# A change to a kernel

A Trainium2 kernel in raw Bass. Each change is traced through the code before it is run; then its result is given, and at the end why.

## The inputs

From the reference program:

~~~python
kernel_name = 'mk_gnn_ffn_d2_gnn_r16_6e0166'
~~~

The reference program's inputs, by name, type and shape:

~~~text
x: float32 [6250, 256]
src: int32 [100000]
dst: int32 [100000]
edge_attr_64: float32 [100000, 64]
edge_weight: float32 [100000]
L0_gnn_w_self: float32 [256, 256]
L0_gnn_w_neigh: float32 [256, 256]
L0_ffn_sW1: float32 [256, 256]
L0_ffn_sb1: float32 [256]
L0_ffn_sW2: float32 [256, 128]
L0_ffn_sb2: float32 [128]
L0_ffn_sW3: float32 [128, 256]
L0_ffn_sb3: float32 [256]
L0_ffn_eW1: float32 [4, 256, 128]
L0_ffn_eb1: float32 [4, 128]
L0_ffn_eW2: float32 [4, 128, 64]
L0_ffn_eb2: float32 [4, 64]
L0_ffn_eW3: float32 [4, 64, 256]
L0_ffn_eb3: float32 [4, 256]
L0_ffn_gW: float32 [256, 4]
L0_ffn_gb: float32 [4]
L1_gnn_u: float32 [64, 128]
L1_gnn_W1: float32 [448, 512]
L1_gnn_b1: float32 [512]
L1_gnn_W2: float32 [512, 256]
L1_gnn_b2: float32 [256]
L1_ffn_Wg: float32 [8, 256]
L1_ffn_bg: float32 [8]
L1_ffn_W1: float32 [8, 1024, 256]
L1_ffn_b1: float32 [8, 1024]
L1_ffn_W2: float32 [8, 256, 1024]
L1_ffn_b2: float32 [8, 256]
~~~

## The kernel

This version passes the check below. Parts that the changes do not touch are left out, as marked.

~~~python
import concourse.bass as bass
from concourse import mybir
from contextlib import ExitStack
import itertools
import math
P = 128
D = 256
N = 6250
NT = -(-N // P)
NP = NT * P
G = 7
NG = NT // G
# ... lines 13 to 17 left out
NB = NT + 1
# ... lines 19 to 30 left out
NI4 = -(-(-(-E // (P * RUN)) + NT - 1) // STEP4) * STEP4
# ... lines 32 to 41 left out
ITEMS4 = tuple((c1 - c0) // RUN + NT - 1 for c0, c1 in SEGMENTS)
# ... lines 43 to 46 left out
assert COUNT_ITS * SLOTS + 1 == NT + 1
assert COUNT_ITS * SLOTS + NT + 1 - SLOTS <= FIRST
NRANK = RANKS * (UNTIL - FIRST) // 8
assert NRANK >= NT + 1
# ... lines 51 to 54 left out
NX = 8
HX = 1024
# ... lines 57 to 92 left out
    def add(self, instruction):
        self.n += 1
        instruction.then_inc(self.sem, 1)
    def sync(self):
        self.engine.wait_ge(self.sem, self.base + self.n)
def wide(v, n):
    return v.unsqueeze(2).to_broadcast([P, v.shape[1], n])
# ... lines 100 to 112 left out
def build(nc, a, out):
# ... lines 114 to 122 left out
    with ctx:
# ... lines 124 to 129 left out
        psum = ctx.enter_context(nc.psum_tensor("psum", [P, 8, 512], f32))
# ... lines 131 to 134 left out
        xr = sb("xr", [P, NT, D])
        rstd = sb("rstd", [P, NT])
        nmr = sb("nmr", [P, NT])
# ... lines 138 to 141 left out
        arena = sb("arena", [P, ARENA])
# ... lines 143 to 175 left out
        def top_two(own, gt, g1, rev, n, k0=0, k1=G):
            t = slice(k0, k1)
            for v, o, eq, sc, key, src in (("v1", "o1", "eq", "sc", "k1", "g"), ("v2", "o2", "eq2", "sc2", "k2", "g2")):
# ... lines 179 to 185 left out
                own.add(nc.vector.tensor_tensor(gt[sc][:, t, :], gt[eq][:, t, :], rev[:, 0:n].unsqueeze(1).to_broadcast([P, k1 - k0, n]), ALU.mult))
# ... lines 187 to 191 left out
        def two_weights(own, g1, k0=0, k1=G):
# ... lines 193 to 200 left out
        if True:
# ... lines 202 to 236 left out
            ddif = sb("ddif", [P, NT], f32, ph)
            geq = sb("geq", [P, IJ, NT], f32, ph)
            prod = sb("prod", [P, IJ, NT], f32, ph)
# ... lines 240 to 270 left out
            with nc.Block() as block:
                @block.sync
                def _(sp):
# ... lines 274 to 291 left out
                    sp.dma_start(item_d.unsqueeze(0), row4_i[:, :, :]).then_inc(s_rst, 16)
# ... lines 293 to 351 left out
                def _(act):
# ... lines 353 to 376 left out
                    act.dma_start(xd_d[NX * CAP:NX * CAP + SPARE * P, :].rearrange("(r p) d -> p r d", p=P),
                                  zero[:, :].unsqueeze(1).to_broadcast([P, SPARE, ED])).then_inc(s_xdz, 16)
# ... lines 379 to 410 left out
                def _(dve):
# ... lines 412 to 431 left out
                    nc.vector.tensor_tensor(below[:, :, :], ends_f[:, :].unsqueeze(2).to_broadcast([EQ, 2 * EJ, NB]),
                                            thr[0:EQ, :].unsqueeze(1).to_broadcast([EQ, 2 * EJ, NB]), ALU.is_lt).then_inc(s_cum, 1)
                    for g in range(NG):
# ... lines 435 to 445 left out
                        if g == 3:
# ... lines 447 to 451 left out
                            nc.vector.scalar_tensor_tensor(it_src[:, :], src_p, float(NT), src_t, ALU.mult, ALU.add).then_inc(s_ec, 1)
# ... lines 453 to 477 left out
                    def item_tables(first, end):
# ... lines 479 to 481 left out
                        own.add(nc.vector.tensor_tensor(geq[:, :, :], iend[:, 0:NT].unsqueeze(1).to_broadcast([P, IJ, NT]),
                                                        item_f[:, :].unsqueeze(2).to_broadcast([P, IJ, NT]), ALU.is_le))
# ... lines 484 to 487 left out
                        own.add(nc.vector.tensor_tensor(ddif[:, :], dif[:, 1:NB], dif[:, 0:NT], ALU.subtract))
                        own.sync()
                        own.add(nc.vector.tensor_tensor(prod[:, :, :], geq[:, :, :],
                                                        ddif[:, :].unsqueeze(1).to_broadcast([P, IJ, NT]), ALU.mult))
# ... lines 492 to 500 left out
                    own.add(nc.vector.tensor_tensor(upto[:, :, :], item_f[:, :].unsqueeze(2).to_broadcast([P, IJ, NB]),
                                                    c0_i[:, 0:NB].unsqueeze(1).to_broadcast([P, IJ, NB]), ALU.subtract))
# ... lines 503 to 507 left out
                    own.add(nc.vector.tensor_tensor(upto[:, :, :], upto[:, :, :], ni[:, :].unsqueeze(1).to_broadcast([P, IJ, NB]), ALU.min))
# ... lines 509 to 536 left out
                    def onehots(i, u, run):
                        dve.wait_ge(s_mm, i + 1)
                        nc.vector.scalar_tensor_tensor(
                            hot[:, u, :, :], iota_p.unsqueeze(1).to_broadcast([P, RUN, P]), tile_b0[:, ds(i, 1)],
                            dst_c[:, ds((run - 1) * RUN, RUN)].unsqueeze(2).to_broadcast([P, RUN, P]), ALU.add, ALU.is_equal).then_inc(s_hot, 1)
# ... lines 542 to 615 left out
                def _(pe):
# ... lines 617 to 630 left out
                    for j in range(IJ):
                        nc.tensor.matmul(psum[:, 7, j * P:(j + 1) * P], tab[:, 0, j:j + 1].to_broadcast([P, P]), ident[:, :], start=True, stop=True)
# ... lines 633 to 671 left out
        s_hc5 = sem("l1_hidden")
# ... lines 673 to 679 left out
        gate_room = Room(arena, ARENA - (NT + 2) * NX, ARENA)
        logit2 = sb("logit2", [P, NT, NX], f32, gate_room)
        fgc = sb("fgc", [P, 2, NX], f32, gate_room)
        ph3 = Room(arena, NC + PARTS * SC * ER, ARENA - (NT + 2) * NX)
        if True:
# ... lines 685 to 698 left out
            xs = sb("xs", [P, G, D], f32, ph3)
            yr = sb("yr", [P, G, D], f32, ph3)
            tT = sb("tT", [P, 4, 4, P], f32, ph3)
            ss = sb("ss", [P, G], f32, ph3)
            nrm = sb("nrm", [P, G], f32, ph3)
            rn = sb("rn", [P, G], f32, ph3)
            ln = {n: sb("ln_" + n, s, f32, ph3) for n, s in
                  (("stats", [P, G, 6]), ("mv", [P, G, 2]), ("sd", [P, G]), ("rstd", [P, G]), ("nmr", [P, G]))}
            yT = sb("yT", [P, 2, G * P], f32, ph3)
            h2 = sb("h2", [P, 3, G * P], f32, ph3)
            fg = h2[:, 0, 0:2 * NX].rearrange("p (c e) -> p c e", c=2)
            rev_i = h2[:, 1, 0:8].bitcast(i32)
            gt = {n: sb("gt_" + n, [P, G, 4], f32, ph3) for n in ("l", "e", "g", "eq", "sc", "o1", "g2", "sc2", "o2")}
            gt["eq2"] = gt["eq"]
            g1 = {n: sb("g1_" + n, [P, G], f32, ph3) for n in ("m", "s", "r", "v1", "k1", "v2", "k2", "d", "x", "t", "w1", "w2")}
            cf = sb("cf", [P, G, 5], f32, ph3)
            cfT = sb("cfT", [5, G * P], f32, ph3)
            gw1 = sb("gw1", [P, 2, 4, P], f32, ph3)
            def nth(c, g):
                return len(CHAINS) * g + c
            def tiles_to(c, g):
                return G * g + c * len(CHAINS[0])
            def span(c):
                return slice(CHAINS[c][0], CHAINS[c][-1] + 1)
            def columns(c):
                return slice(CHAINS[c][0] * P, (CHAINS[c][-1] + 1) * P)
            def tile_of(c, bank, i):
                return psum[:, 4 * c + bank + i // 2, i % 2 * D:(i % 2 + 1) * D]
            def gate_part(c):
                return psum[:, 4 * c, 0:len(CHAINS[c]) * NX]
            gate_sums = psum[:, 3, 0:NX]
            aggT = sums[0:EA + 1, :, :]
            twice = sums[0:2 * EA, :, :]
            rows4 = spare[:, 0:STEP4 * RUN * ER].rearrange("p (u c f) -> p u c f", u=STEP4, c=RUN)
            tables = spare[:, STEP4 * RUN * ER:STEP4 * RUN * ER + 3 * NL].rearrange("p (n i) -> p n i", n=3)
            items4, tile_bi, tile_b = tables[0:2, 0, :].bitcast(i32), tables[:, 1, :].bitcast(i32), tables[:, 2, :]
            degrees = spare[0:NB, STEP4 * RUN * ER + 3 * NL:STEP4 * RUN * ER + 3 * NL + P]
            hot4 = h1[:, :, :].rearrange("p m n -> p (m n)")[:, 0:RING * RUN * P].rearrange("p (u c n) -> p u c n", u=RING, c=RUN)
            iota4 = psum[:, RING - 1, 0:P]
            def bank4(u):
                return u % RING if u % RING < RING - 1 else u % RING - HALF4
            def freed4(u):
                return u + 1 + HALF4 if bank4(u) == RING - 1 - HALF4 else u + 1
            LANDED = tuple(tuple(sum(16 * EACH for b in range(c1 // EACH) if b % TURNS == turn) for turn in range(TURNS)) for c0, c1 in SEGMENTS)
            weights = Room(arena, 0, ARENA)
            fw2 = sb("fw2", [P, NX, HX // P, D], f32, weights)
            fb1 = sb("fb1", [P, NX, HX // P], f32, weights)
            ph6 = Room(arena, weights.at, ARENA - (NT + 2) * NX)
            run0 = sb("run0", [P, NX], f32, ph6)
            run6 = sb("run6", [P, NX], f32, ph6)
            gw1e = spare[0:2 * EA, 3 * G * ED + D:3 * G * ED + D + 4 * P].rearrange("p (m n) -> p m n", m=4)
            u0 = sb("u0", [P, 1], f32, ph6)
            gb1 = sb("gb1", [P, 4], f32, ph6)
            hbias = sb("hbias", [P, 4], f32, ph6)
            gw2 = sb("gw2", [P, 4, D + NX], f32, ph6)
            gb2 = spare[:, 3 * G * ED:3 * G * ED + D]
            gb2c = sb("gb2c", [P, 2], f32, ph6)
            fbg = spare[:, 3 * G * ED + D + 4 * P + 0 * NX:3 * G * ED + D + 4 * P + 1 * NX]
            rev5 = spare[:, 3 * G * ED + D + 4 * P + 1 * NX:3 * G * ED + D + 4 * P + 2 * NX]
            rev5_i = spare[:, 3 * G * ED + D + 4 * P + 2 * NX:3 * G * ED + D + 4 * P + 3 * NX].bitcast(i32)
            spread = sb("spread", [P, G, P], f32, ph6)
            xs6 = spare[:, 0:3 * G * ED].rearrange("p (u k d) -> p u k d", u=3, k=G)
            token = sb("token", [P, NT], i32, ph6)
# ... lines 762 to 768 stand in the diff
            both6 = sb("both6", [P, G, NX], f32, ph6)
            cnt6 = sb("cnt6", [P, NX], f32, ph6)
            bas6 = sb("bas6", [P, NX], f32, ph6)
            pos6 = sb("pos6", [P, G, NX], f32, ph6)
            sel6 = sb("sel6", [P, 2, G, NX], f32, ph6)
            pl6 = sb("pl6", [P, 2, G], f32, ph6)
            id6 = sb("id6", [P, 3, 2, G], i32, ph6)
            run_i = sb("run_i", [P, NX], i32, ph6)
            g5 = {n: sb("g5_" + n, [P, G], f32, ph6) for n in ("v1", "k1", "v2", "k2", "d", "x", "t", "w1", "w2")}
            off_i = sb("off_i", [1, NTAB], i32, ph6)
            part_i = spare[:, 3 * G * ED + D + 4 * P + 3 * NX:3 * G * ED + D + 4 * P + 4 * NX].bitcast(i32)
            s_c5 = sem("l1_constants")
            s_lgp = sem("gate_parts_in_psum")
            s_lge = sem("gate_parts_moved")
            s_own4 = sem("later_vector_own")
            s_one = sem("l1_onehot_ready")
            s_prd = sem("l1_products")
            s_add = sem("l1_added")
            s_row4 = [sem(f"l1_rows_loaded{u}") for u in range(STEP4)]
            s_deg = sem("l1_degrees_in_psum")
            s_deg_in = sem("l1_degrees_moved")
            s_w3 = sem("weights")
            s_own3 = sem("l0_vector_own")
            s_c3 = sem("l0_constants")
            s_xs = sem("l0_normalised")
            s_t1 = sem("l0_transposed")
            s_t1c = sem("l0_columns")
            s_gnn = sem("l0_gnn_products")
            s_ss = sem("l0_squares")
            s_nrm = sem("l0_norms")
            s_v3 = sem("l0_variance")
            s_sd3 = sem("l0_deviation")
            s_ln3 = sem("l0_rstd")
            s_y = sem("l0_ffn_rows")
            s_t2 = sem("l0_ffn_transposed")
            s_yT = sem("l0_ffn_columns")
            s_lg = sem("l0_logits")
            s_mx = sem("l0_shifted")
            s_ex = sem("l0_exponentials")
            s_df = sem("l0_gate_gap")
            s_ex2 = sem("l0_gate_ratio")
            s_cf = sem("l0_coefficients")
            s_h1 = sem("l0_hidden1_products")
            s_h1c = sem("l0_hidden1")
            s_h2 = sem("l0_hidden2_products")
            s_h2c = sem("l0_hidden2")
            s_cT = sem("l0_coefficients_transposed")
            s_cTc = sem("l0_coefficient_columns")
            s_gbr = sem("l0_gates_spread")
            s_h2g = sem("l0_hidden2_gated")
            s_y3 = sem("l0_ffn_products")
            s_x2 = sem("l0_rows_done")
            s_hxo = [sem(f"l1_part_out{c}") for c in range(len(CHAINS))]
            with nc.Block() as block:
                @block.sync
                def _(sp):
                    attr = a["attr"].rearrange("(p c) f -> p c f", p=P)
                    for dst, src in (
                        (gw1[:, :, :, :], a["g_W1"][0:D, :].rearrange("(c p) (m n) -> p c m n", p=P, n=P)),
                        (w_self[:, :, :], a["w_self"].rearrange("(c p) n -> p c n", p=P)),
                        (w_neigh[:, :, :], a["w_neigh"].rearrange("(c p) n -> p c n", p=P)),
                        (w1[:, :, 0:2, :], a["sW1"].rearrange("(c p) (m n) -> p c m n", p=P, n=P)),
                        (w2s[:, :, :], a["sW2"].rearrange("(c p) n -> p c n", p=P)),
# ... lines 832 to 835 left out
                        (b3[4:5, :], a["sb3"].unsqueeze(0)),
                        (gw[:, :, :], a["gW"].rearrange("(c p) n -> p c n", p=P)),
                        (fg[:, :, :], a["f_Wg"].rearrange("(c p) e -> p c e", p=P)),
                        (gb[:, :], a["gb"].unsqueeze(0)),
                        (b1[:, 0:2], a["sb1"].rearrange("(m p) -> p m", p=P)),
                        (b1[:, 2:6], a["eb1"].rearrange("e p -> p e")),
                        (b2[:, 0:1], a["sb2"].unsqueeze(1)),
# ... lines 843 to 856 left out
                    with nc.allow_non_contiguous_dma(reason="a few hundred biases"):
                        for dst, src in (
                            (gw1e[0:EA, :, :], a["g_W1"][D:D + EA, :].rearrange("p (m n) -> p m n", n=P)),
                            (gw1e[EA:2 * EA, :, :], a["g_W1"][D:D + EA, :].rearrange("p (m n) -> p m n", n=P)),
                            (gw1u, a["g_W1"][D + EA:D + EA + P, :].rearrange("p (m n) -> p m n", n=P)),
                            (u0[:, :], a["g_u"][0, :].unsqueeze(1)),
                            (gb1[:, :], a["g_b1"].rearrange("(m p) -> p m", p=P)),
                            (gw2[:, :, 0:D], a["g_W2"].rearrange("(m p) n -> p m n", p=P)),
                            (gw2T[:, 0:2, :], a["g_W2T"][0:P, :].rearrange("p (h n) -> p h n", h=2)),
                            (gw2T[:, 2:4, :], a["g_W2T"][P:D, :].rearrange("p (h n) -> p h n", h=2)),
                            (gb2[:, :], a["g_b2"].partition_broadcast(P)),
                            (gb2c[:, :], a["g_b2"].rearrange("(c p) -> p c", p=P)),
# ... lines 869 to 873 left out
                    sp.dma_start(degrees_d.unsqueeze(0), aggT[EA:EA + 1, :, :]).then_inc(s_deg_in, 16)
# ... lines 875 to 878 left out
                def _(pool):
# ... lines 880 to 906 left out
                    for g in range(NG):
                        x = xr[:, g * G:(g + 1) * G, :]
                        pool.tensor_tensor(x, x, gb2[:, :].unsqueeze(1).to_broadcast([P, G, D]), ALU.add).then_inc(s_c5, 1)
                @block.scalar
                def _(act):
# ... lines 912 to 1009 left out
                    act.wait_ge(s_t1, NT)
# ... lines 1011 to 1035 left out
                def _(pe):
# ... lines 1037 to 1132 left out
                    def part(c, g):
# ... lines 1134 to 1149 left out
                        for i, k in enumerate(CHAINS[c]):
                            for j in range(2):
                                last = nc.tensor.matmul(gate_part(c)[:, i * NX:(i + 1) * NX], yT[:, j, k * P:(k + 1) * P], fgc[:, j, :],
# ... lines 1153 to 1194 left out
                def _(dve):
# ... lines 1196 to 1288 left out
                    def gate_rows2(c, g):
                        dve.wait_ge(s_lgp, nth(c, g) + 2)
                        nc.vector.tensor_tensor(logit2[:, tiles(c, g), :], gate_part(c).rearrange("p (k e) -> p k e", e=NX),
# ... lines 1292 to 1294 left out
                    nc.vector.scalar_tensor_tensor(fgc[:, :, :], gate_sums.unsqueeze(1).to_broadcast([P, 2, NX]), -1.0 / D, fg[:, :, :],
# ... lines 1296 to 1342 left out
                    dve.wait_ge(s_t1, NT)
# ... lines 1344 to 1348 left out
                    def onehots(it, u):
                        dve.wait_ge(s_row4[u], it * 16 + 16)
                        dve.wait_ge(s_prd, STEP4 - RING + it * STEP4 + u + 1)
                        nc.vector.scalar_tensor_tensor(
                            hot4[:, u % RING, :, :], iota4.unsqueeze(1).to_broadcast([P, RUN, P]), tile_b[:, ds(it * STEP4 + u, 1)],
                            rows4[:, u, :, EA + 1:EA + 2].bitcast(i32).to_broadcast([P, RUN, P]), ALU.add, ALU.is_equal).then_inc(s_one, 1)
                    for u in range(HALF4):
                        onehots(0, u)
                    def add(it, u, tile):
                        dve.wait_ge(s_prd, STEP4 + it * STEP4 + u + 1)
                        dve.wait_ge(s_add, RING + it * STEP4 + u)
                        there = aggT[:, ds(tile, 1), :].squeeze(1)
                        nc.vector.tensor_tensor(there, there, psum[0:EA + 1, bank4(u), 0:P], ALU.add).then_inc(s_add, 1)
# ... lines 1362 to 1390 left out
        if True:
# ... lines 1392 to 1415 left out
            flat = h5[:, :, :].rearrange("p m n -> p (m n)")
# ... lines 1417 to 1445 left out
            s_u5 = sem("l1_global_product")
            s_hadd = sem("l1_parts_added")
# ... lines 1448 to 1450 left out
            s_gl6 = sem("moe_first_terms")
            s_df6 = sem("moe_gate_gap")
            s_ex6 = sem("moe_gate_ratio")
            with nc.Block() as block:
                @block.sync
                def _(sp):
                    for g in range(1, NG):
                        sp.dma_start(twice[EA:2 * EA, g * G:(g + 1) * G, :], twice[0:EA, g * G:(g + 1) * G, :]).then_inc(s_deg_in, 16)
                    def second_weights(e):
                        sp.dma_start(fw2[:, e, :, :], a["f_W2"][e].rearrange("(m p) n -> p m n", p=P)).then_inc(s_w7, 16)
# ... lines 1461 to 1486 left out
                    sp.wait_ge(s_o5, NT)
                    for u in range(2):
                        load_wide(u, u)
                    sp.wait_ge(s_x3, NT)
                    sp.dma_start(out["y"][(NT - G) * P:NP, :].rearrange("(t p) d -> p t d", p=P), xr[:, NT - G:NT, :]).then_inc(s_sum, 16)
# ... lines 1492 to 1527 left out
                def _(pool):
                    pool.iota(rev5_i[:, :], pattern=[[-1, NX]], base=NX, channel_multiplier=0).then_inc(s_c5, 1)
                    pool.iota(run_i[:, :], pattern=[[CAP, NX]], base=-1, channel_multiplier=0).then_inc(s_c5, 1)
                    pool.iota(token[:, :], pattern=[[P, NT]], base=0, channel_multiplier=1).then_inc(s_c5, 1)
# ... lines 1532 to 1605 left out
                def _(act):
# ... lines 1607 to 1615 left out
                    def hidden(g):
                        for q in range(8):
                            m, (c0, c1) = q % 4, HALVES[q // 4]
                            act.wait_ge(s_hadd, g * 8 + q + 1)
                            nc.scalar.activation(h5[:, m, c0:c1], h5[:, m, c0:c1], ACT.Relu,
                                                 bias=hbias[:, m:m + 1]).then_inc(s_hc5, 1)
# ... lines 1622 to 1634 left out
                    hidden(0)
                    act.wait_ge(s_t5, PHASES * 2 + 4)
                    node_rows(2)
                    for g in range(1, NG):
                        deviation(ln6, g - 1, s_v6, s_sd6)
                        gate_rows(g - 1)
                        hidden(g)
                        ratio(g - 1)
                        if g + 2 < NG:
                            act.wait_ge(s_t5, PHASES * 2 + (g + 1) * 2 + 2)
                            node_rows(g + 2)
                    deviation(ln6, NG - 1, s_v6, s_sd6)
                    gate_rows(NG - 1)
                    act.wait_ge(s_w7, 16 * (NX + 2))
                    act.wait_ge(s_tab, FIRST_TABLE)
                    act.wait_ge(s_sum, 16 * STORED)
                    act.sem_inc(s_yb, 1)
                    def wide_relu(j, e, m):
                        act.wait_ge(s_const, 1)
                        act.wait_ge(s_m1, j * M + m + 2)
                        for i in range(2):
                            nc.scalar.activation(wide_hT[:, m + i, :], psum[:, 1 + m // 2, i * W:(i + 1) * W], ACT.Relu,
                                                 bias=fb1[:, ds(e, 1), m + i]).then_inc(s_hta, 1)
                    def wide_weigh(j, u, e):
                        act.wait_ge(s_meta, j + 1)
                        for h in range(2):
                            act.wait_ge(s_const, 1)
                            act.wait_ge(s_yb, j * 2 + h + 2)
                            nc.scalar.activation(wide_y[:, u, h, :], wide_y[:, u, h, :], ACT.Copy,
                                                 scale=wide_meta[:, u, h, ds(e + 1, 1)]).then_inc(s_yw, 1)
                    def wide_block(j, u):
                        e = act.value_load(etab[0:1, ds(j, 1)], min_val=0, max_val=NX - 1)
                        wide_relu(j, e, 0)
                        if isinstance(j, int) and j == 0:
                            ratio(NG - 1)
                        wide_relu(j, e, 4)
                        wide_weigh(j, u, e)
                    for u in range(2):
                        wide_block(u, u)
                    with act.Fori(1, NFIRST // 2) as it:
                        for u in range(2):
                            wide_block(it * 2 + u, u)
                    act.wait_ge(s_tab, TABLES)
                    with act.Fori(NFIRST // 2, NWIDE // 2) as it:
                        for u in range(2):
                            wide_block(it * 2 + u, u)
                    def narrow(j, u):
                        e = act.value_load(etab[0:1, ds(j + NARROW, 1)], min_val=0, max_val=NX - 1)
                        for m in (0, 4):
                            act.wait_ge(s_const, 1)
                            act.wait_ge(s_m1, j * M + m + 2 + M * NWIDE)
                            for i in range(2):
                                nc.scalar.activation(hT[:, m + i, :], psum[:, 1 + m // 2, i * P:(i + 1) * P], ACT.Relu,
                                                     bias=fb1[:, ds(e, 1), m + i]).then_inc(s_hta, 1)
                        act.wait_ge(s_yb, j + 2 + ADDED)
                        act.wait_ge(s_const, 1)
                        act.wait_ge(s_meta, j + 1 + TURNED)
                        nc.scalar.activation(yb[:, u, :], yb[:, u, :], ACT.Copy, scale=meta[:, u, ds(e + 1, 1)]).then_inc(s_yw, 1)
                    with act.Fori(0, NBLK // 2) as it:
                        for u in range(2):
                            narrow(it * 2 + u, u)
                    narrow(NBLK - 1, 0)
                @block.tensor
# ... lines 1698 to 1711 stand in the diff
                            nc.tensor.matmul(psum[0:2 * EA, n, 0:c1 - c0], ones[:, 0:2 * EA], spread[:, c0 // P:c1 // P, :].rearrange("p k n -> p (k n)"),
                                             start=True, stop=True).then_inc(s_t5, 1)
                    def hidden(g):
                        pe.wait_ge(s_tc5, PHASES * 2 + g * 2 + 2)
                        pe.wait_ge(s_x3, g * G)
                        for q in range(8):
                            m, (c0, c1) = q % 4, HALVES[q // 4]
                            if q >= 4 and q % 2 == 0:
                                pe.wait_ge(s_hadd, g * 8 + q - 2)
                            low = EA * (q % 2) if g else 0
                            mean = twice[low:low + EA, ds(g * G + c0 // P, (c1 - c0) // P), :].rearrange("p k n -> p (k n)")
                            nc.tensor.matmul(psum[:, 4 + q % 4, 0:c1 - c0], gw1e[low:low + EA, m, :], mean, start=True, stop=True).then_inc(s_h5, 1)
                    def counts(g):
                        bank = 7 if g == NG - 1 else 3
                        pe.wait_ge(s_n7, g + 1)
                        nc.tensor.matmul(psum[:, bank, 0:NX], ones[:, :], cnt6[:, :], start=True, stop=True)
                        nc.tensor.matmul(psum[:, bank, NX:2 * NX], upper[:, :], cnt6[:, :], start=True, stop=True).then_inc(s_o7, 1)
                    def node(g, k):
                        if k in (0, 4):
                            pe.wait_ge(s_hc5, PHASES * 4 + g * 8 + k + 4)
                        if k == 0:
                            pe.wait_ge(s_hadd, g * 8 + 8)
                        if k >= 4:
                            pe.wait_ge(s_x3, g * G + k - 3)
# ... lines 1736 to 1745 stand in the diff
                        hidden(g)
                        if g + 1 < NG:
                            reciprocals(g + 1)
                        for k in range(G):
                            if k == 4:
                                counts(g - 1)
                            node(g, k)
                    pe.wait_ge(s_tab, FIRST_TABLE)
                    def expert(j):
                        return pe.value_load(etab[0:1, ds(j, 1)], min_val=0, max_val=NX - 1)
                    def wide_transpose(j, u, n):
                        pe.wait_ge(s_in[u], n)
                        if not isinstance(j, int):
                            pe.wait_ge(s_xc, j)
                        for c in range(2):
                            for h in range(2):
                                last = nc.tensor.transpose(psum[:, 0, c * W + h * P:c * W + (h + 1) * P],
                                                           wide_x[:, u, h, c * P:(c + 1) * P], ident[:, :])
                        last.then_inc(s_xt, 1)
                    wide_transpose(0, 0, 32)
                    pe.wait_ge(s_w7, 16 * (NX + 2))
                    pe.wait_ge(s_pl7, NG - 1)
                    def wide_block(j, u, n):
                        e = expert(j)
                        pe.wait_ge(s_xc, j + 1)
                        for m in range(M):
                            for c in range(2):
                                last = nc.tensor.matmul(psum[:, 1 + m // 2, m % 2 * W:(m % 2 + 1) * W],
                                                        wide_w[:, u, c, m * P:(m + 1) * P], wide_xT[:, c, :],
                                                        start=c == 0, stop=c == 1)
                            last.then_inc(s_m1, 1)
                        wide_transpose(j + 1, 1 - u, n)
                        if isinstance(j, int) and j == 0:
                            counts(NG - 1)
                        for h in range(2):
                            for m in range(M):
                                if h == 0 and m % 2 == 0:
                                    pe.wait_ge((s_hta, s_htd)[m // 2 % 2], j * (M // 2) + m // 4 * 2 + 2)
                                if h == 0 and m == 0:
                                    pe.wait_ge(s_yb, j * 2 + 1)
                                last = nc.tensor.matmul(psum[:, 5 + h, 0:D], wide_hT[:, m, h * P:(h + 1) * P],
                                                        fw2[:, ds(e, 1), m, :].squeeze(1), start=m == 0, stop=m == M - 1)
                            last.then_inc(s_m2, 1)
                    for u in range(2):
                        wide_block(u, u, 32 + u * 32)
                    with pe.Fori(1, NFIRST // 2) as it:
                        for u in range(2):
                            wide_block(it * 2 + u, u, it * 32 + 32 + u * 32)
                    pe.wait_ge(s_tab, TABLES)
                    with pe.Fori(NFIRST // 2, NWIDE // 2) as it:
                        for u in range(2):
                            wide_block(it * 2 + u, u, it * 32 + 32 + u * 32)
                    def transpose_x(j, u, n):
                        pe.wait_ge(s_in[u], n + LOADED)
                        pe.wait_ge(s_xc, j + TURNED)
                        for c in range(2):
                            last = nc.tensor.transpose(psum[:, 0, c * P:(c + 1) * P], xb[:, u, c * P:(c + 1) * P], ident[:, :])
                        last.then_inc(s_xt, 1)
                    def hidden(j, u, n):
                        pe.wait_ge(s_xc, j + 1 + TURNED)
                        pe.wait_ge(s_wn[u], n)
                        for m in range(M):
                            for c in range(2):
                                last = nc.tensor.matmul(psum[:, 1 + m // 2, m % 2 * P:(m % 2 + 1) * P],
                                                        wide_w[:, u, c, m * P:(m + 1) * P], xbT[:, u, c, :], start=c == 0, stop=c == 1)
                            last.then_inc(s_m1, 1)
                    def rows(j, u, e):
                        for m in range(M):
                            if m % 2 == 0:
                                pe.wait_ge((s_hta, s_htd)[m // 2 % 2], j * (M // 2) + m // 4 * 2 + 2 + HALF_M)
                            if m == 0:
                                pe.wait_ge(s_yb, j + ADDED)
                            last = nc.tensor.matmul(psum[:, 5 + u, 0:D], hT[:, m, :], fw2[:, ds(e, 1), m, :].squeeze(1), start=m == 0, stop=m == M - 1)
                        last.then_inc(s_m2, 1)
                    transpose_x(0, 0, 16)
                    with pe.Fori(0, NBLK // 2) as it:
                        for u in range(2):
                            j = it * 2 + u
                            now = expert(j + NARROW)
                            hidden(j, u, it * 16 + 16)
                            transpose_x(j + 1, 1 - u, it * 16 + 16 + u * 16)
                            rows(j, u, now)
                    now = expert(NBLK - 1 + NARROW)
                    hidden(NBLK - 1, 0, NBLK // 2 * 16 + 16)
                    rows(NBLK - 1, 0, now)
                @block.vector
                def _(dve):
                    own = Chain(dve, s_own5)
                    dve.wait_ge(s_c5, NG + 6)
                    own.add(nc.vector.tensor_copy(rev5[:, :], rev5_i[:, :]))
# ... lines 1836 to 1846 stand in the diff
                            if g == 1:
                                dve.wait_ge(s_deg_in, 32 + 16 * (NG - 1))
                            high = 2 * EA if g else EA
                            mean = twice[0:high, ds(g * G + c0 // P, (c1 - c0) // P), :]
                            nc.vector.tensor_tensor(mean, mean, psum[0:high, n, 0:c1 - c0].rearrange("p (k n) -> p k n", n=P), ALU.mult).then_inc(s_tc5, 1)
                    def add_parts(g):
                        dve.wait_ge(s_hx, g * 16 + 16)
                        for q in range(8):
                            m, (c0, c1) = q % 4, HALVES[q // 4]
                            dve.wait_ge(s_h5, PHASES * 4 + g * 8 + q + 1)
                            nc.vector.tensor_tensor(h5[:, m, c0:c1], psum[:, 4 + q % 4, 0:c1 - c0], hx5[:, m, c0:c1], ALU.add).then_inc(s_hadd, 1)
                    def statistics(g, k):
                        dve.wait_ge(s_x3, g * G + k + 1)
                        last = nc.vector.bn_stats(ln6["stats"][:, k, :], xr[:, ds(g * G + k, 1), :].squeeze(1))
                        if k == G - 1:
                            own.add(last)
                    def node_sums(g, ks):
                        for k in ks:
                            dve.wait_ge(s_o5, g * G + k + 1)
                            own.add(nc.vector.tensor_tensor(gt5["g"][:, k, :], psum[:, 4 + k % 4, D:D + NX], logit2[:, g * G + k, :], ALU.add))
                            x = xr[:, ds(g * G + k, 1), :].squeeze(1)
                            nc.vector.tensor_tensor(x, psum[:, 4 + k % 4, 0:D], x, ALU.add).then_inc(s_x3, 1)
                            if k:
                                statistics(g, k - 1)
                            if k == G - 1:
                                statistics(g, k)
                    def deviations(g):
                        own.sync()
                        for k in range(G):
                            last = nc.vector.bn_aggr(ln6["mv"][:, k, :], ln6["stats"][:, k, :])
                        last.then_inc(s_v6, 1)
                        dve.wait_ge(s_sd6, PHASES + g + 1)
                        own.add(nc.vector.reciprocal(ln6["rstd"][:, :], ln6["sd"][:, :]))
                        own.sync()
                        nc.vector.scalar_tensor_tensor(ln6["nmr"][:, :], ln6["mv"][:, :, 0], -1.0, ln6["rstd"][:, :],
                                                       ALU.mult, ALU.mult).then_inc(s_ln6, 1)
                    def gates(g):
                        own.add(nc.vector.tensor_tensor(gt5["g"][:, :, :], gt5["g"][:, :, :], wide(ln6["rstd"][:, :], NX), ALU.mult))
                        own.sync()
                        own.add(nc.vector.tensor_tensor(gt5["g"][:, :, :], gt5["g"][:, :, :], fbg[:, :].unsqueeze(1).to_broadcast([P, G, NX]), ALU.add))
                        own.sync()
                        top_two(own, gt5, g5, rev5, NX)
                        nc.vector.tensor_tensor(g5["d"][:, :], g5["v2"][:, :], g5["v1"][:, :], ALU.subtract).then_inc(s_df6, 1)
                        dve.wait_ge(s_ex6, g + 1)
                        two_weights(own, g5)
                        own.add(nc.vector.tensor_copy(xs6[:, g % 3, :, D].bitcast(i32), token[:, ds(g * G, G)]))
                        own.add(nc.vector.tensor_tensor(gt5["sc"][:, :, :], gt5["o1"][:, :, :], wide(g5["w1"][:, :], NX), ALU.mult))
                        own.add(nc.vector.tensor_tensor(gt5["sc2"][:, :, :], gt5["o2"][:, :, :], wide(g5["w2"][:, :], NX), ALU.mult))
                        own.add(nc.vector.tensor_tensor(both6[:, :, :], gt5["o1"][:, :, :], gt5["o2"][:, :, :], ALU.add))
                        own.sync()
                        nc.vector.tensor_reduce(cnt6[:, :], both6[:, :, :].rearrange("p t e -> p e t"), AX.X, ALU.add).then_inc(s_n7, 1)
                        own.add(nc.vector.tensor_tensor(xs6[:, g % 3, :, D + 1:ED], gt5["sc"][:, :, :], gt5["sc2"][:, :, :], ALU.add))
                    def places(g):
                        dve.wait_ge(s_o7, g + 1)
                        own.add(nc.vector.tensor_tensor(bas6[:, :], psum[:, 7 if g == NG - 1 else 3, NX:2 * NX], run6[:, :], ALU.add))
                        own.sync()
                        own.add(nc.vector.tensor_tensor(run6[:, :], psum[:, 7 if g == NG - 1 else 3, 0:NX], run6[:, :], ALU.add))
                        for e in range(NX):
                            own.add(nc.vector.tensor_tensor_scan(pos6[:, :, e], both6[:, :, e], both6[:, :, e], bas6[:, e:e + 1], ALU.add, ALU.bypass))
                        own.sync()
                        for n, of in enumerate(("o1", "o2")):
                            own.add(nc.vector.tensor_tensor(sel6[:, n, :, :], gt5[of][:, :, :], pos6[:, :, :], ALU.mult))
                        own.sync()
                        for n in range(2):
                            own.add(nc.vector.tensor_reduce(pl6[:, n, :], sel6[:, n, :, :], AX.X, ALU.add))
                        own.sync()
                        nc.vector.tensor_copy(id6[:, g % 3, :, :], pl6[:, :, :]).then_inc(s_pl7, 1)
                        own.sync()
# ... lines 1915 to 1920 stand in the diff
                        own.add(nc.vector.tensor_scalar(nb_s[:, :], nb_i[:, :], 8, None, ALU.arith_shift_right))
                        own.sync()
                        own.add(nc.vector.tensor_copy(more8[:, :], nb_s[:, :]))
                        own.sync()
                        if start is not None:
                            own.add(nc.vector.scalar_tensor_tensor(more8[:, :], start[:, 0:NX], -1.0 / W, more8[:, :], ALU.mult, ALU.add))
                            own.sync()
                        own.add(nc.vector.tensor_tensor_scan(jump8[:, k, :], more8[:, :], more8[:, :], 0.0, ALU.add, ALU.bypass))
                        own.sync()
                        own.add(nc.vector.tensor_scalar(end8[:, k, 1:NX + 1], jump8[:, k, :], float(limit), float(W), ALU.min, ALU.mult))
                        own.sync()
                        own.add(nc.vector.tensor_tensor(full, end8[:, k, 1:NX + 1], end8[:, k, 0:NX], ALU.subtract))
                    def expert_rows(k, a0, a1):
                        own.add(nc.vector.tensor_tensor(ge8[:, a0:a1, :], end8[0:1, k, 1:NX + 1].unsqueeze(1).to_broadcast([1, a1 - a0, NX]),
                                                        off_f[:, a0:a1].unsqueeze(2).to_broadcast([1, a1 - a0, NX]), ALU.is_le))
                        own.sync()
                        own.add(nc.vector.tensor_reduce(row_b[:, a0:a1], ge8[:, a0:a1, 0:NX - 1], AX.X, ALU.add))
                        own.sync()
                        own.add(nc.vector.tensor_copy(etab[:, a0:a1], row_b[:, a0:a1]))
                        own.add(nc.vector.tensor_tensor(ge8[:, a0:a1, :], ge8[:, a0:a1, :],
                                                        jump8[0:1, k, :].unsqueeze(1).to_broadcast([1, a1 - a0, NX]), ALU.mult))
                        own.sync()
                        own.add(nc.vector.tensor_reduce(row_b[:, a0:a1], ge8[:, a0:a1, :], AX.X, ALU.add))
                        own.sync()
                    def places_of(a0, a1):
                        own.add(nc.vector.tensor_tensor(row_b[:, a0:a1], off_f[:, a0:a1], row_b[:, a0:a1], ALU.add))
                        own.sync()
                        own.add(nc.vector.tensor_copy(rtab[:, a0:a1], row_b[:, a0:a1]))
                        own.sync()
                        dve.sem_inc(s_tab, 1)
                    def early_counts():
                        own.add(nc.vector.tensor_tensor(early8[:, :], run6[:, :], run0[:, :], ALU.subtract))
                    def first_table():
                        own.sync()
                        own.add(nc.vector.tensor_copy(nb_i[:, :], early8[:, :]))
                        own.add(nc.vector.tensor_copy(off_f[:, :], off_i[:, :]))
                        own.add(nc.vector.memset(end8[:, :, 0:1], 0.0))
                        own.add(nc.vector.memset(used8[:, NX:NX + 1], 0.0))
                        own.sync()
                        blocks_of(0, 0, NFIRST, used8[:, 0:NX], None, NFIRST)
                        own.sync()
                        own.add(nc.vector.tensor_scalar(jump8[:, 0, :], used8[:, 0:NX], -1.0, float(CAP), ALU.mult, ALU.add))
                        own.sync()
                        expert_rows(0, 0, NFIRST)
                        places_of(0, NFIRST)
                    def fillers():
                        nc.vector.memset(zero8[:, 0:D], 0.0).then_inc(s_n7, 1)
                        nc.vector.memset(zero8[:, D + 1:ED], 0.0).then_inc(s_n7, 1)
                        own.add(nc.vector.tensor_scalar(part_f[:, :], part_i[:, :], 1.0, None, ALU.add))
                        own.add(nc.vector.tensor_tensor(nb_f[:, :], run6[:, :], run0[:, :], ALU.subtract))
                        own.sync()
                        own.add(nc.vector.tensor_tensor(pad_f[:, :], part_f[:, :], run6[:, :], ALU.add))
                        own.add(nc.vector.tensor_copy(nb_i[:, :], nb_f[:, :]))
                        own.sync()
                        nc.vector.tensor_copy(pad_i[:, :], pad_f[:, :]).then_inc(s_pl7, 1)
                    def other_tables():
                        b0, c0 = NFIRST, NWIDE + 2
                        own.sync()
                        blocks_of(0, b0, c0, early8[:, :], used8, NWIDE - NFIRST)
                        own.add(nc.vector.tensor_tensor(jump8[:, 0, :], used8[:, 1:NX + 1], used8[:, 0:NX], ALU.subtract))
                        own.add(nc.vector.tensor_scalar(off_f[:, b0:c0], off_f[:, b0:c0], float(-NFIRST * W), None, ALU.add))
                        own.sync()
                        own.add(nc.vector.scalar_tensor_tensor(jump8[:, 0, :], jump8[:, 0, :], float(CAP), early8[:, :], ALU.add, ALU.subtract))
# ... lines 1984 to 2089 left out
def kernel(**inputs):
# ... lines 2091 to 2095 left out
    arrays = {
        "x": _np.pad(given["x"], ((0, NP - N), (0, 0))).reshape(NT, P, D).transpose(1, 0, 2),
# ... lines 2098 to 2128 left out
~~~

## The check

Each version is built for the chip and then run in the instruction-level simulator with its race detector on. The run must end, and the outputs must be finite and agree with the reference within bounds. A version can fail by a data race, a semaphore race, a deadlock, NaN or inf, wrong values, a read of memory that it has not written, or a refusal by the build. The simulator fills memory that was never written with NaN and refuses most reads of bytes that still belong to an earlier tile.

## Change 1, to the kernel above

~~~diff
--- before.py
+++ after.py
@@ -762,7 +762,7 @@
             hx5 = sb("hx5", [P, 4, G * P], f32, ph6)
             h5 = sb("h5", [P, 4, G * P], f32, ph6)
             gw1u = h5[:, :, 0:P]
-            gw2T = h5[:, :, P:3 * P]
+            gw2T = fw2[:, NX - 2, 0:4, :]
             ln6 = {n: sb("ln6_" + n, s, f32, ph6) for n, s in
                    (("stats", [P, G, 6]), ("mv", [P, G, 2]), ("sd", [P, G]), ("rstd", [P, G]), ("nmr", [P, G]), ("nil", [P, 4]))}
             gt5 = {n: sb("gt5_" + n, [P, G, NX], f32, ph6) for n in ("g", "eq", "sc", "o1", "g2", "eq2", "sc2", "o2")}
@@ -1698,14 +1698,16 @@
                 def _(pe):
                     pe.wait_ge(s_w3, 16 * (19 + 11))
                     for m in range(4):
-                        last = nc.tensor.matmul(psum[:, 0, m:m + 1], gw1u[:, m, :], u0[:, :], start=True, stop=True)
-                    for m in range(4):
+                        last = nc.tensor.matmul(psum[:, 2, m:m + 1], gw1u[:, m, :], u0[:, :], start=True, stop=True)
+                    last.then_inc(s_u5, 1)
+                    def gate_columns():
+                        for m in range(4):
+                            for c in range(2):
+                                nc.tensor.matmul(psum[:, 3, m * NX:(m + 1) * NX], gw2T[:, 2 * c + m // 2, m % 2 * P:(m % 2 + 1) * P], fgc[:, c, :],
+                                                 start=c == 0, stop=c == 1)
                         for c in range(2):
-                            last = nc.tensor.matmul(psum[:, 0, (m + 1) * NX:(m + 2) * NX], gw2T[:, 2 * c + m // 2, m % 2 * P:(m % 2 + 1) * P], fgc[:, c, :],
-                                                    start=c == 0, stop=c == 1)
-                    for c in range(2):
-                        last = nc.tensor.matmul(psum[:, 0, 5 * NX:6 * NX], gb2c[:, c:c + 1].to_broadcast([P, P]), fgc[:, c, :], start=c == 0, stop=c == 1)
-                    last.then_inc(s_u5, 1)
+                            last = nc.tensor.matmul(psum[:, 3, 4 * NX:5 * NX], gb2c[:, c:c + 1].to_broadcast([P, P]), fgc[:, c, :], start=c == 0, stop=c == 1)
+                        last.then_inc(s_u5, 1)
                     def reciprocals(g):
                         pe.wait_ge(s_a5, PHASES + g + 1)
                         for n, (c0, c1) in enumerate(HALVES):
@@ -1736,10 +1738,11 @@
                         for m in range(4):
                             last = nc.tensor.matmul(psum[:, 4 + k % 4, 0:D + NX], h5[:, m, k * P:(k + 1) * P], gw2[:, m, :], start=m == 0, stop=m == 3)
                         last.then_inc(s_o5, 1)
-                    pe.wait_ge(s_gl6, 1)
                     reciprocals(0)
                     hidden(0)
+                    gate_columns()
                     reciprocals(1)
+                    pe.wait_ge(s_gl6, 1)
                     for k in range(G):
                         node(0, k)
                     for g in range(1, NG):
@@ -1836,11 +1839,7 @@
                     own.add(nc.vector.tensor_copy(run0[:, :], run_i[:, :]))
                     own.add(nc.vector.tensor_copy(run6[:, :], run_i[:, :]))
                     dve.wait_ge(s_u5, 1)
-                    nc.vector.tensor_tensor(hbias[:, :], psum[:, 0, 0:4], gb1[:, :], ALU.add)
-                    nc.vector.tensor_copy(gw2[:, :, D:D + NX], psum[:, 0, NX:5 * NX].rearrange("p (m e) -> p m e", e=NX))
-                    nc.vector.tensor_tensor(logit2[:, :, :], logit2[:, :, :], psum[:, 0, 5 * NX:6 * NX].unsqueeze(1).to_broadcast([P, NT, NX]),
-                                            ALU.add).then_inc(s_gl6, 1)
-                    dve.wait_ge(s_gl6, 1)
+                    own.add(nc.vector.tensor_tensor(hbias[:, :], psum[:, 2, 0:4], gb1[:, :], ALU.add))
                     def node_columns(g):
                         for n, (c0, c1) in enumerate(HALVES):
                             dve.wait_ge(s_t5, PHASES * 2 + g * 2 + n + 1)
@@ -1915,6 +1914,10 @@
                     own.sync()
                     node_columns(0)
                     add_parts(0)
+                    dve.wait_ge(s_u5, 2)
+                    own.add(nc.vector.tensor_tensor(logit2[:, :, :], logit2[:, :, :], psum[:, 3, 4 * NX:5 * NX].unsqueeze(1).to_broadcast([P, NT, NX]), ALU.add))
+                    nc.vector.tensor_copy(gw2[:, :, D:D + NX], psum[:, 3, 0:4 * NX].rearrange("p (m e) -> p m e", e=NX)).then_inc(s_gl6, 1)
+                    own.sync()
                     node_columns(1)
                     node_sums(0, range(G))
                     def blocks_of(k, a0, a1, full, start, limit):
~~~

### Trace

1. The diff, hunk by hunk.
 - `gw2T`: moved from `h5[:, :, P:3 * P]` to `fw2[:, NX - 2, 0:4, :]`, [P, 4, 256] fp32 either way.
 - PE head: the `gw1u` product goes to bank 2 columns 0:4 and gets its own `s_u5` increment. The other products become `gate_columns()`, in bank 3 columns 0:40, with a second `s_u5` increment.
 - PE order: `pe.wait_ge(s_gl6, 1)` moves from before `reciprocals(0)` to after `reciprocals(1)`. `gate_columns()` is issued after `hidden(0)`.
 - DVE head: only `hbias` is left, from bank 2, through `own.add`; the `s_gl6` self-wait goes.
 - DVE after `add_parts(0)`: wait `s_u5` 2, then `logit2` update, `gw2` copy with `s_gl6`, `own.sync()`.

2. Shapes of the new view. `fw2` is [P, 8, 8, 256], so index 6 with 0:4 gives [P, 4, 256]. The loads write `gw2T[:, 0:2, :]` and `gw2T[:, 2:4, :]` from [P, 2, 256] sources. `gate_columns` reads index 2c + m//2, at most 3, and columns 0:128 or 128:256. All indices are in range, and every plane read is loaded under that name. PE waits `s_w3` for 16 * 30 at its head, which is before every use.

3. Which bytes are these? `weights` starts at 0, and one expert is 8 * 256 = 2048 words, so `gw2T` covers words 12288 to 13312 of the arena. `ph6` begins after `weights`, so no `ph6` buffer lies there. Could an older tenant (`ph3`, or the arena below `ph3`) still be in use when the loads in the previous block run? `h5` also lies in an arena shared with `ph3`, so those loads already needed a wait for earlier tenants. The lines holding it (843 to 856) are left out, as is the value of `NC + PARTS * SC * ER`. The printed lines neither show a live tenant there nor rule one out.

4. Who else writes `fw2[:, 6]`? Only `second_weights(6)` on the sync queue, in the same block as `gate_columns`. Previously `fw2` was free of readers until the experts; now this load must follow the second `s_u5` increment. The calls are in lines 1461 to 1486, left out. What can be inferred: `hx5` is one buffer, and `add_parts(g)` waits `s_hx` g * 16 + 16, so reloads of `hx5` must follow `s_hadd` of the phase before. If expert 6 is loaded behind a reload of phase 2 or later, DVE has already passed `dve.wait_ge(s_u5, 2)`, and the order holds. If all eight loads are issued at once, it is a race. This stays open, with no printed line that breaks it.

5. PSUM bank 2. PE writes columns 0:4 and increments `s_u5`; DVE waits 1 and reads. The next printed users of bank 2 are the wide matmuls (`1 + m // 2`), long after. `reciprocals` uses banks 0 and 1 via `HALVES`, and `hidden` uses 4 to 7. Since bank 0 no longer holds these products, removing the `s_gl6` wait before `reciprocals(0)` leaves no reader of bank 0 exposed.

6. PSUM bank 3. Each of the five column groups is opened by c = 0 and closed by c = 1 before the next opens. The Trainium skill says a first matmul clears only written-bits over the bank, never data; finished groups therefore keep their sums. Columns are m * 8 to 32, then 32:40, and DVE reads 0:32 and 32:40. The next writer is `counts(0)` at g = 1, k = 4, which waits `s_n7` 1, incremented in `gates(0)`, after DVE's `own.sync()` and the bank 3 reads. Is the `gw2` copy itself covered? It increments `s_gl6`, which PE waits for before `node(0, 0)`, so its bank read is complete by `counts(0)`.

7. `hbias`. Its reader is ScalarE's `hidden`, which waits `s_hadd`. DVE issues `own.add(hbias)`, then the context line `own.sync()` before `node_columns(0)`, then `add_parts(0)`. The write has completed before any `s_hadd` increment.

8. `h5`. `add_parts(0)` overwrites the `gw1u` columns. DVE waited `s_u5` 1, which rides on the last `gw1u` matmul; the Trainium skill says matmuls complete in program order, so all four are done. The second reader, `gw2T`, has left `h5`, so the later `gate_columns` reads nothing that `add_parts` writes.

9. `logit2` and `gw2`. The `logit2` update is counted by `own`, and the added `own.sync()` precedes `node_sums(0, ...)`. `gw2` columns D:D+NX are read first by `node(0, 0)`, after `s_gl6` 1. Columns 0:D were loaded under `s_w3`. Each DVE instruction has one PSUM tensor input, and the outputs are SBUF fp32, which is legal. The removed self-wait ordered `hbias`, `gw2` and `logit2`, and each now has its own line.

10. Does anything wait in a circle? PE: `reciprocals(0)`, `hidden(0)`, where q = 4 waits `s_hadd` 2 and q = 6 waits 4. DVE meanwhile runs `node_columns(0)` (wait `s_t5`) and `add_parts(0)` (wait `s_h5`), neither needing `s_gl6`. PE then issues `gate_columns` without a wait, giving `s_u5` = 2; DVE proceeds to `s_gl6` and `node_columns(1)`. PE's `reciprocals(1)` needs `s_a5` from another engine; its feeder `node_rows(2)` waits `s_t5` for PHASES * 2 + 4, which `reciprocals(1)` supplies, ahead of the `s_gl6` wait. A ScalarE wait on `s_gl6` before the first rows would close a circle, but the printed lines of that engine have none, and part of it is left out.

11. Semaphore counts. `s_u5` goes 1 then 2, both from PE in order, waited at 1 and 2 by DVE. `s_gl6` still totals 1. `own` gains counts through `Chain.add`, and `sync` follows `self.n`, so later waits adjust.

12. Operands of `gate_columns`: `fgc` lies in `gate_room`, above the end of `ph6`, and `gb2c` is in `ph6` under `s_w3`. Neither is overwritten in the printed lines between the old and the new place of use.

13. Weighing. Every printed hand-over closes. The riskiest access is the `gw2T` read inside `fw2[:, 6]` against `second_weights(6)`, and against an older arena tenant at load time; a fault there would be a data race. The printed `dve.wait_ge(s_u5, 2)` ahead of phase 1 orders any expert load placed behind later phases. With no printed line showing a break, the forecast is a pass, with the data race as the main alternative.

Verdict before the run: it passes the check (chance of passing: 69 in 100).

### Result

The version passed the check. It also gave the right result on a Trainium2 chip.

## Why change 1 passed

A near version failed with a data race:

~~~text
RaceCondition: Single-core race (core 0)
READ(arena) without proper synchronization with prior op WRITE(arena) which is Activation instruction #1944, but this READ is only synchronized with Activation instructions through #1936.
Prior Instruction I-17198 : ACT Activation wait:S[l1_parts_added]>=1 out=[dt.float32@arena_set+22060:[[27160, 128], [1, 512]]] in=[dt.float32@arena_set+22060:[[27160, 128], [1, 512]], dt.float32@arena_set+16469:[[27160, 128], [1, 1]], 1, 0] func=ActivationFunctionType.Relu  update:S[l1_hidden]++1
[cut]
~~~

From that version to this one:

~~~diff
--- before.py
+++ after.py
@@ -763,5 +763,5 @@
             h5 = sb("h5", [P, 4, G * P], f32, ph6)
             gw1u = h5[:, :, 0:P]
-            gw2T = h5[:, :, P:3 * P]
+            gw2T = fw2[:, NX - 2, 0:4, :]
             ln6 = {n: sb("ln6_" + n, s, f32, ph6) for n, s in
                    (("stats", [P, G, 6]), ("mv", [P, G, 2]), ("sd", [P, G]), ("rstd", [P, G]), ("nmr", [P, G]), ("nil", [P, 4]))}
~~~

The change issues `gate_columns()` on the PE after `hidden(0)`, where it used to run at the block's head. By then other engines are rewriting `h5`: `add_parts(0)` stores `nc.vector.tensor_tensor(h5[:, m, c0:c1], ...)`, and ScalarE's `hidden` puts a Relu over the same bytes. A `gw2T` left in `h5` would be read behind those writes. PE's `hidden(0)` waits `s_hadd` up to 4 at q = 6, which covers the adds over these columns, but no PE wait covers the Relu.

`gw2T = fw2[:, NX - 2, 0:4, :]` keeps the read right by placing it outside `h5`.

The near version differs only in that line, with `gw2T = h5[:, :, P:3 * P]`. Its message names as prior write the Relu at `arena_set+22060`, 512 wide, with its wait on `l1_parts_added`. Adding the `ph6` buffers up from 16448 puts `h5` at 22060 and `hbias` at 16469, both as the message prints. The write is therefore `h5[:, 0, 0:512]`. The reader is cut off; the likely one is a `gate_columns` matmul, synchronised with Activation only through #1936 while the write is #1944. Ordering alone would not have saved it, because the weights are already overwritten (not run).

The deciding rule, from the code and the message: a read moved later needs its source intact and ordered. `gw1u` may stay in `h5`, since `dve.wait_ge(s_u5, 1)` precedes `add_parts(0)`.

The trace in hindsight. The forecast was right. Step 8 decided it: "has left `h5`" is the point the near version's race confirms.

Step 10 holds one false statement: "its feeder `node_rows(2)`". `reciprocals(1)` waits `s_a5` at PHASES + 2, and `node_rows(2)` itself waits for `s_t5` at PHASES * 2 + 4, which `reciprocals(1)` completes, so `node_rows(2)` comes after it and cannot feed it. Were it the feeder, the two would deadlock.

Steps 3 and 4 rested on left-out lines: the older arena tenants and the place of `second_weights(6)`. The pass settles both for the simulated run, as it does step 10's unseen ScalarE waits. The message also gives `hbias` at 16469, which agrees with `weights` ending at 16448.

To carry over. When a product is issued later on its engine, list every write to its operands' bytes between the old and new place, overlapping views included; either a semaphore must hold those writes back or the operand must live elsewhere.
